# A change to a kernel

A Trainium2 kernel in raw Bass. Each change is traced through the code before it is run; then its result is given, and at the end why.

## The inputs

From the reference program:

~~~python
kernel_name = 'mk_gnn_resnorm_d2_gnn_r8_b1e5bc'
~~~

The reference program's inputs, by name, type and shape:

~~~text
x: float32 [6250, 128]
src: int32 [106250]
dst: int32 [106250]
edge_attr_64: float32 [106250, 64]
edge_weight: float32 [106250]
L0_gnn_w1: float32 [128, 128]
L0_gnn_w2: float32 [128, 128]
L0_gnn_a: float32 [1, 128]
L1_gnn_We1: float32 [64, 128]
L1_gnn_be1: float32 [128]
L1_gnn_We2: float32 [128, 128]
L1_gnn_be2: float32 [128]
L1_gnn_Wt: float32 [1, 128]
L1_gnn_bt: float32 [128]
L1_gnn_Wn1: float32 [256, 128]
L1_gnn_bn1: float32 [128]
L1_gnn_Wn2: float32 [128, 128]
L1_gnn_bn2: float32 [128]
~~~

## The kernel

This version passes the check below. Parts that the changes do not touch are left out, as marked.

~~~python
from contextlib import ExitStack
import concourse.bass as bass
from concourse import mybir
ALU = mybir.AluOpType
ACT = mybir.ActivationFunctionType
F32 = mybir.dt.float32
BF16 = mybir.dt.bfloat16
I32 = mybir.dt.int32
AX = mybir.AxisListType
P = 128
C = 128
NODES = 6250
EDGES = 106250
HEADS = 8
HC = C // HEADS
DC = HEADS + 1
EC = 64
NB = -(-NODES // P)
NCH = 7
NC = NB // NCH
QE = 512
NQ = -(-EDGES // QE)
QP = NQ // 2
TAIL = EDGES - (NQ - 1) * QE
GQ, GT = 3, 12
NG = -(-NQ // GQ)
RG = 4
LASTQ = NQ - (NG - 1) * GQ
W = 64
NP = 6400
HALO = 2
BT = GT + 2 * HALO
NO_NODE = 30000
BIG = float(2 ** 100)
EPS = 1e-5
NT = -(-EDGES // P)
RB = 4
assert NCH * NC == NB and 2 * QP == NQ and NQ % RB == 0
def is_int(v):
    return isinstance(v, int)
def need(eng, sem, value):
    if is_int(value) and value <= 0:
        return
    eng.wait_ge(sem, value)
def build(nc, x, src, dst, attr, ew, w1, w2, a, We1, be1, We2, be2, Wt, bt, Wn1, bn1, Wn2, bn2,
          hi_d, y_d, rel_d, scan_d, max_d, sum_d, agg_d, out):
    with ExitStack() as ctx:
        def sb(name, shape, dt=F32):
            return ctx.enter_context(nc.sbuf_tensor(name, shape, dt))
        def sem(name):
            return ctx.enter_context(nc.semaphore(name))
        T = sb("T", [P, 2 * NB, 3, C], BF16)
        acc = sb("acc", [P, 2, NP])
        L = sb("L", [P, RG, BT * HEADS])
        G = sb("G", [P, RG, GT * C])
# ... lines 56 to 59 left out
        V = sb("V", [P, GQ, QE])
        E = sb("E", [P, GQ, QE])
# ... lines 62 to 68 left out
        XM = sb("XM", [P, P])
        EXT = sb("EXT", [P, P])
        EXs = sb("EXs", [P, GT, DC])
        R64 = sb("R64", [P, NQ * 4])
        IDX = sb("IDX", [P, NQ * 4], I32)
# ... lines 74 to 84 left out
        cols = sb("cols", [P, 8])
# ... lines 86 to 88 left out
        wN1 = sb("wN1", [P, 2, C])
# ... lines 90 to 99 left out
        TF = T[:, :, :, :].rearrange("p b k c -> p (b k c)").bitcast(F32)
# ... lines 101 to 108 left out
        DR = V[0:QP, 0:2, :]
        DS = oh2[0:QP, 0:2 * QE].rearrange("p (k e) -> p k e", k=2)
# ... lines 111 to 123 left out
        LG = acc[:, :, :].rearrange("p k n -> p (k n)")
# ... lines 125 to 129 left out
        LB = msg[:, 0:HEADS * P].rearrange("p (h e) -> p h e", h=HEADS)
        LM = E[:, 0:2, :].rearrange("p k e -> p (k e)").rearrange("p (h e) -> p h e", h=HEADS)
# ... lines 132 to 136 left out
        CW = NCH * C
        def chunk_buffers(at):
            return [T2[:, (at + i) * CW:(at + i + 1) * CW].rearrange("p (b c) -> p b c", b=NCH) for i in range(2)]
        xc = chunk_buffers(0)
        xs = chunk_buffers(2)
        yS = chunk_buffers(4)
        x1T = T2[:, 6 * CW:7 * CW]
        T3 = T2[:, 7 * CW:2 * NB * C]
        Yb = T3[:, 0:RB * QE].rearrange("p (r c) -> p r c", r=RB)
        ewB = T3[:, RB * QE:2 * RB * QE].rearrange("p (r c) -> p r c", r=RB)
# ... lines 147 to 149 left out
        twS = G[:, 0, 0:QE]
# ... lines 151 to 156 left out
        ps = [ctx.enter_context(nc.psum_tensor(f"ps{i}", [P, 512], F32)) for i in range(8)]
# ... lines 158 to 209 left out
        s_m = {n: sem("mid_" + n) for n in ("gT", "dmax", "rd", "gat", "xs", "st", "mv", "ve", "sd", "rs", "nm",
                                            "x1", "xT", "xTc", "y", "ys", "cl")}
        s_mx = [sem(f"mid_x_loaded_{i}") for i in range(2)]
        s_yw = [sem(f"y_written_{i}") for i in range(2)]
        s_gy = [sem(f"y_gathered_{i}") for i in range(RB)]
        s_at = [sem(f"attributes_loaded_{i}") for i in range(RB)]
        s_ew = [sem(f"edge_weights_loaded_{i}") for i in range(RB)]
        s_b = {n: sem("edge_" + n) for n in ("at", "atc", "h1", "r1", "ef", "tw", "efs", "z", "zs", "h", "oh",
                                             "agg", "acc", "idx", "cl")}
# ... lines 219 to 239 left out
        def pair_of(pair, part, blocks):
            flat = T[:, :, :, :].rearrange("p b k c -> p b (k c)")
            if is_int(pair):
                return flat[:, 4 * pair:4 * pair + 2 * blocks:2, part * C:(part + 1) * C]
            return flat[:, bass.ds(4 * pair, blocks, 2), part * C:(part + 1) * C]
        def passed(eng, name):
            eng.sem_inc(s_passed[name], 1)
        def quads(g):
            return LASTQ if is_int(g) and g == NG - 1 else GQ
        def run_steps(eng, step):
            for g in range(RG):
                step(g, g % RG, g // RG)
            turns = (NG - 1 - RG) // RG - 1
            with eng.Fori(0, turns) as k:
                for i in range(RG):
                    step(RG * k + RG + i, i, k + 1)
            for g in range(RG + RG * turns, NG + 2):
                step(g, g % RG, g // RG)
        def stage(g, lag):
            if is_int(g):
                return g - lag if 0 <= g - lag < NG else None
            return g - lag
        def later(q, lag):
            if is_int(q):
                return q - lag if 0 <= q - lag < NQ else None
            return q - lag
        def slot(r, k, lag):
            d = r - lag
            return d % RB, k + d // RB
        def run_edges(eng, edge):
            for q in range(2 * RB):
                edge(q, q % RB, q // RB)
            with eng.Fori(2, NQ // RB - 1) as k:
                for r in range(RB):
                    edge(k * RB + r, r, k)
            for q in range(NQ - RB, NQ + 4):
                edge(q, q % RB, q // RB)
        @block.sync
        def _(sp):
            sp.dma_start(W12[:, 0:C], w1).then_inc(s_w, 16)
            sp.dma_start(W12[:, C:2 * C], w2).then_inc(s_w, 16)
            FB = NB - 1
# ... lines 282 to 301 left out
            for i, v in enumerate((a.rearrange("o c -> (o c)"), be1, be2, Wt.rearrange("o c -> (o c)"), bt)):
                sp.dma_start(cols[:, i:i + 1], v.rearrange("(c o) -> c o", o=1)).then_inc(s_col, 16)
            sp.dma_start(wE1[:, :], We1).then_inc(s_col, 16)
            sp.dma_start(wE2[:, :], We2).then_inc(s_col, 16)
            sp.dma_start(wN1[:, :, :], Wn1.rearrange("(k p) c -> p k c", p=P)).then_inc(s_col, 16)
            sp.dma_start(wN2[:, :], Wn2).then_inc(s_col, 16)
            sp.dma_start(bn1B[:, :], bn1.rearrange("(o c) -> o c", o=1).to_broadcast([P, C])).then_inc(s_col, 16)
# ... lines 309 to 345 left out
            with sp.Else():
                def step(g, s, n):
                    f = stage(g, 0)
                    if f is not None:
                        need(sp, s_ohT, GQ * (f - RG + 1))
                        cnt = quads(f) * QE
                        sp.dma_start(Dbc[:, s, 0:cnt],
                                     rel_d[bass.ds(f * (GQ * QE), cnt)].rearrange("(o e) -> o e", o=1)
                                     .to_broadcast([P, cnt])).then_inc(s_db[s], 16)
                        need(sp, s_lx, f - RG + 1)
                        passed(sp, "sp")
                        sp.dma_start(Dsc[:, s, :], bass.AP(scan_d.tensor, f * (GT * P), [[P, BT], [1, P + 1]])
                                     ).then_inc(s_ds[s], 16)
                run_steps(sp, step)
                sp.wait_ge(s_acc, 2 * NQ)
            def load_x(c):
                if c >= NC:
                    return
                need(sp, s_m["xs"], c - 1)
                b1 = min((c + 1) * NCH, FB)
                if b1 < (c + 1) * NCH:
                    sp.dma_start(xc[c % 2][0:NODES - FB * P, NCH - 1, :], x[FB * P:NODES, :]).then_inc(s_mx[c % 2], 16)
                sp.dma_start(xc[c % 2][:, 0:b1 - c * NCH, :],
                             x[c * CW:b1 * P, :].rearrange("(b p) c -> p b c", p=P)).then_inc(s_mx[c % 2], 16)
            load_x(0)
            load_x(1)
            for c in range(NC):
                sp.wait_ge(s_m["ys"], c + 1)
                sp.dma_start(y_d[c * CW:(c + 1) * CW, :].rearrange("(b p) c -> p b c", p=P),
                             yS[c % 2]).then_inc(s_yw[c % 2], 16)
                load_x(c + 2)
            with sp.If(sp.value_load(unusual[0:1, 0:1], min_val=0, max_val=4 * P) > 0):
                sp.wait_ge(s_m["cl"], 1)
                sp.dma_start(agg_d.rearrange("(p b) c -> p (b c)", p=P), accH[:, 0:NB * C]
                             ).then_inc(s_3["table"], 16)
                def load_tile(t, n):
                    sp.wait_ge(s_3["turn"], t + 1)
                    passed(sp, "sp")
                    sp.dma_start(at0[0:n, :], attr[bass.ds(t * P, n), :]).then_inc(s_3["at"], 16)
                    sp.dma_start(ew0[:, 0:n], ew[bass.ds(t * P, n)].rearrange("(o e) -> o e", o=1)
                                 .to_broadcast([P, n])).then_inc(s_3["ew"], 16)
                with sp.Fori(0, NT - 1) as t:
                    load_tile(t, P)
                load_tile(NT - 1, EDGES - (NT - 1) * P)
                sp.wait_ge(s_3["turn"], NT + 1)
                with sp.Fori(0, NB) as b:
# ... lines 392 to 394 left out
            with sp.Else():
                def load(q, r, last=False):
                    need(sp, s_b["at"], q - RB + 1)
                    need(sp, s_b["tw"], q - RB + 1)
                    if not last:
                        sp.dma_start(atB[:, r, :].rearrange("p (t c) -> p t c", c=EC),
                                     attr[bass.ds(q * QE, QE), :].rearrange("(t p) c -> p t c", p=P)).then_inc(s_at[r], 16)
                        sp.dma_start(ewB[:, r, :], ew[bass.ds(q * QE, QE)].rearrange("(o e) -> o e", o=1)
                                     .to_broadcast([P, QE])).then_inc(s_ew[r], 16)
                        return
                    full = TAIL // P
# ... lines 406 to 409 left out
                    sp.dma_start(atB[0:TAIL - full * P, r, full * EC:(full + 1) * EC],
                                 attr[e0 + full * P:EDGES, :]).then_inc(s_at[r], 16)
                    sp.dma_start(ewB[:, r, 0:TAIL], ew[e0:EDGES].rearrange("(o e) -> o e", o=1)
                                 .to_broadcast([P, TAIL])).then_inc(s_ew[r], 16)
                for q in range(RB):
                    load(q, q)
# ... lines 416 to 418 left out
                for q in range(NQ - RB, NQ):
                    load(q, q % RB, q == NQ - 1)
            for c in range(NC):
                sp.wait_ge(s_f["x1"], c + 1)
                b1 = min((c + 1) * NCH, FB)
                sp.dma_start(out[c * CW:b1 * P, :].rearrange("(b p) c -> p b c", p=P),
                             yS[c % 2][:, 0:b1 - c * NCH, :]).then_inc(s_out[c % 2], 16)
            last = yS[(NC - 1) % 2]
            sp.dma_start(out[FB * P:NODES, :], last[0:NODES - FB * P, NCH - 1, :]).then_inc(s_out[(NC - 1) % 2], 16)
            sp.wait_ge(s_out[0], 16 * ((NC + 1) // 2 + NC % 2))
            sp.wait_ge(s_out[1], 16 * (NC // 2 + 1 - NC % 2))
        @block.gpsimd
        def _(pool):
# ... lines 432 to 457 left out
                def gathered(row, table, k, done):
                    pool.indirect_dma_start(out=row, out_offset=None, in_=table,
                                            in_offset=bass.IndirectOffsetOnAxis(ap=idx[:, 0, k:k + 1], axis=0)
                                            ).then_inc(done, 16)
                def scattered(row, table, done):
                    pool.indirect_dma_start(out=table, out_offset=bass.IndirectOffsetOnAxis(ap=idx[:, 0, 1:2], axis=0),
                                            in_=row, in_offset=None).then_inc(done, 16)
# ... lines 465 to 490 left out
            with pool.Else():
                def step(g, s, n):
                    f = stage(g, 0)
                    if f is None:
                        return
                    pool.wait_ge(s_idx, f + 1)
                    need(pool, s_msg, f - RG + 1)
                    passed(pool, "pool")
                    for t in range(quads(f) * 4):
                        pool.indirect_dma_start(
                            out=G[:, s, t * C:(t + 1) * C], out_offset=None, in_=hi_d[:, :],
                            in_offset=bass.IndirectOffsetOnAxis(ap=idx[:, s, t:t + 1], axis=0)).then_inc(s_g[s][t // 4], 16)
                run_steps(pool, step)
            pool.wait_ge(s_yw[0], 16 * ((NC + 1) // 2))
            pool.wait_ge(s_yw[1], 16 * (NC // 2))
            with pool.If(pool.value_load(unusual[0:1, 0:1], min_val=0, max_val=4 * P) > 0):
                def gathered(row, table, k):
                    pool.indirect_dma_start(out=row, out_offset=None, in_=table,
                                            in_offset=bass.IndirectOffsetOnAxis(ap=idx[:, 0, k:k + 1], axis=0)
                                            ).then_inc(s_3["rows"], 16)
# ... lines 511 to 524 left out
                def gather_y(q, r):
                    pool.wait_ge(s_b["idx"], q + 1)
                    need(pool, s_b["zs"], q - RB + 1)
                    passed(pool, "pool")
                    for t in range(4):
                        pool.indirect_dma_start(
                            out=Yb[:, r, t * C:(t + 1) * C], out_offset=None, in_=y_d[:, :],
                            in_offset=bass.IndirectOffsetOnAxis(ap=idx[:, r, t:t + 1], axis=0)).then_inc(s_gy[r], 16)
# ... lines 533 to 537 left out
        U = ps[0:3]
# ... lines 539 to 541 left out
        def _(act):
# ... lines 543 to 547 left out
            def second_part(pair, r, blocks=2):
                act.wait_ge(s_hr, pair + 1)
                act.activation(pair_of(pair, 1, blocks), hjr[:, r, 0:blocks, :], ACT.Copy).then_inc(s_h2, 1)
            def first_parts(pair, r, k, blocks=2):
                act.wait_ge(s_hh, pair + 1)
                need(act, s_hw[r], 16 * k)
                src_ = ps[2 + r][:, 0:blocks * 2 * C].rearrange("p (b h c) -> p b h c", b=blocks, h=2)
                act.activation(hiS[:, r, 0:blocks, :], src_[:, :, 0, :], ACT.Copy).then_inc(s_hic, 1)
                act.activation(pair_of(pair, 0, blocks), src_[:, :, 1, :], ACT.Copy).then_inc(s_h1, 1)
# ... lines 557 to 567 left out
            def stage_idx(f, s):
                cnt = quads(f) * 4
                act.activation(idx[:, s, 0:cnt], IDX[:, bass.ds(f * GT, cnt)], ACT.Copy).then_inc(s_idx, 1)
            act.wait_ge(s_etc, 16)
            act.wait_ge(s_flag, 1)
            with act.If(act.value_load(unusual[0:1, 0:1], min_val=0, max_val=4 * P) > 0):
                def stage_rows(t, lists, done):
                    for k, rows in enumerate(lists):
                        ins = act.activation(idx[:, 0, k:k + 1], rows[:, bass.ds(t, 1)], ACT.Copy)
                    ins.then_inc(done, 1)
                with act.Fori(0, NT) as t:
# ... lines 579 to 582 left out
                    act.wait_ge(s_1["u"], t + 1)
                    act.activation(u3, ps[2][:, 0:P], ACT.Copy, scale=0.3).then_inc(s_1["v"], 1)
                    act.wait_ge(s_1["log"], t + 1)
                    act.activation(LG[:, bass.ds(t * HEADS, HEADS)], ps[3][:, 0:HEADS], ACT.Copy).then_inc(s_1["lc"], 1)
# ... lines 587 to 591 left out
            with act.Else():
                for f in range(RG):
                    stage_idx(f, f)
                def step(g, s, n):
                    f, b, p = stage(g, 0), stage(g, 1), stage(g, 2)
                    nq = quads(f) if f is not None else 0
                    def scaled(j):
                        if j >= nq:
                            return
                        act.wait_ge(s_u, f * GQ + j + 1)
                        need(act, s_lk, (f - 1) * GQ + j + 1)
                        act.activation(V[:, j, :], U[j][:, :], ACT.Copy, scale=0.3).then_inc(s_v, 1)
                    def keep(of, at, j):
                        if of is None or j >= quads(of):
                            return
                        act.wait_ge(s_log, of * GQ + j + 1)
                        logit = Lp[:, j * 32:(j + 1) * 32]
                        half = HALO * HEADS
                        if j == 0 and (not is_int(of) or of):
                            act.activation(L[:, (at - 1) % RG, BT * HEADS - half:BT * HEADS], logit[:, 0:half], ACT.Copy)
                        if j == GQ - 1:
                            act.activation(L[:, (at + 1) % RG, 0:half], logit[:, half:2 * half], ACT.Copy)
                        act.activation(L[:, at, half + j * 32:half + (j + 1) * 32], logit, ACT.Copy).then_inc(s_lc, 1)
# ... lines 615 to 621 left out
                    if b is not None:
                        act.wait_ge(s_lx, b + 1)
                        need(act, s_r4, b)
                        act.activation(link[:, :], LTp[:, P:2 * P + 1], ACT.Copy, scale=BIG).then_inc(s_mask, 1)
                    keep(b, (s - 1) % RG, 2)
                    scaled(1)
# ... lines 628 to 632 left out
                    if b is not None:
                        act.wait_ge(s_xm, b + 1)
                        need(act, s_ext, b)
                        act.activation(EXT[:, :], XM[:, :], ACT.Exp).then_inc(s_exp, 1)
                run_steps(act, step)
            def scale_rows(c, S, src_x, dst_x):
                act.wait_ge(S["nm"], c + 1)
                for i in range(NCH):
                    ins = act.activation(dst_x[:, i, :], src_x[:, i, :], ACT.Identity,
                                         bias=nm[:, c % 2, i:i + 1], scale=rs[:, c % 2, i:i + 1])
                ins.then_inc(S["x1"], 1)
            def deviation(c, S):
                act.wait_ge(S["ve"], c + 1)
                act.activation(sd[:, c % 2, :], ve[:, c % 2, :], ACT.Sqrt).then_inc(S["sd"], 1)
            for c in range(NC + 1):
                if c < NC:
                    deviation(c, s_m)
                if c >= 1:
                    act.wait_ge(s_m["xT"], c)
                    need(act, s_m["y"], c - 1)
                    act.activation(x1T[:, 0:512], ps[2][:, :], ACT.Copy).then_inc(s_m["xTc"], 1)
                    act.activation(x1T[:, 512:CW], ps[3][:, 0:CW - 512], ACT.Copy).then_inc(s_m["xTc"], 1)
                if c < NC:
                    scale_rows(c, s_m, xs[c % 2], X1[:, c * NCH:(c + 1) * NCH, :])
            with act.If(act.value_load(unusual[0:1, 0:1], min_val=0, max_val=4 * P) > 0):
                with act.Fori(0, NT) as t:
                    act.wait_ge(s_3["turn"], t + 1)
                    act.activation(idx[:, 0, 0:1], IDX[:, bass.ds(t, 1)], ACT.Copy)
                    act.activation(idx[:, 0, 1:2], DSTi[:, bass.ds(t, 1)], ACT.Copy).then_inc(s_3["idx"], 1)
                    act.wait_ge(s_3["h1"], t + 1)
                    act.activation(r1T, ps[2][:, 0:P], ACT.Relu, bias=cols[:, 1:2]).then_inc(s_3["r1"], 1)
                    act.wait_ge(s_3["ew"], 16 * (t + 1))
                    act.activation(twT, ew0, ACT.Sigmoid, bias=cols[:, 4:5], scale=cols[:, 3:4]).then_inc(s_3["tw"], 1)
                    act.wait_ge(s_3["zs"], t + 1)
                    act.activation(hR, zR, ACT.Relu).then_inc(s_3["h"], 1)
            with act.Else():
                def stage_b(q, r):
                    act.activation(idx[:, r, 0:4], IDX[:, bass.ds(q * 4, 4)], ACT.Copy).then_inc(s_b["idx"], 1)
                for q in range(RB):
                    stage_b(q, q)
                def edge(q, r, k):
                    z, e, h = later(q, 3), later(q, 2), later(q, 1)
                    if z is not None:
                        act.wait_ge(s_b["zs"], z + 1)
                        need(act, s_b["agg"], z)
                        act.activation(hS, zS, ACT.Relu).then_inc(s_b["h"], 1)
                        if not is_int(z) or z + RB < NQ:
                            stage_b(z + RB, (r - 3) % RB)
                    if e is not None:
                        rr, kk = slot(r, k, 2)
                        act.wait_ge(s_ew[rr], 16 * (kk + 1))
                        need(act, s_b["efs"], e)
                        act.activation(twS, ewB[:, rr, :], ACT.Sigmoid, bias=cols[:, 4:5],
                                       scale=cols[:, 3:4]).then_inc(s_b["tw"], 1)
                    if h is not None:
                        act.wait_ge(s_b["h1"], h + 1)
                        need(act, s_b["ef"], h)
                        act.activation(r1S, ps[1][:, :], ACT.Relu, bias=cols[:, 1:2]).then_inc(s_b["r1"], 1)
                run_edges(act, edge)
            for c in range(NC):
                deviation(c, s_f)
                need(act, s_out[c % 2], 16 * (c // 2))
                scale_rows(c, s_f, xs[c % 2], yS[c % 2])
        @block.vector
        def _(dve):
            steps = [0]
            def settled(ins):
                steps[0] += 1
                ins.then_inc(s_own, 1)
                dve.wait_ge(s_own, steps[0])
# ... lines 703 to 717 left out
            dve.wait_ge(s_col, 16 * 11)
            dve.tensor_scalar(Aw[:, :], Aw[:, :], cols[:, 0:1], None, ALU.mult)
            dve.wait_ge(s_row, 16)
            settled(dve.tensor_scalar(tabR[:, :], baseR[:, :], -W, None, ALU.bitwise_and))
# ... lines 722 to 749 left out
            def remainder(pair, r, blocks=2):
                dve.wait_ge(s_h1, pair + 1)
                hj = ps[2 + r][:, 0:blocks * 2 * C].rearrange("p (b h c) -> p b h c", b=blocks, h=2)[:, :, 1, :]
                dve.tensor_tensor(hjr[:, r, 0:blocks, :], hj, pair_of(pair, 0, blocks),
                                  ALU.subtract).then_inc(s_hr, 1)
            def third_part(pair, r, blocks=2):
                dve.wait_ge(s_h2, pair + 1)
                dve.tensor_tensor(pair_of(pair, 2, blocks), hjr[:, r, 0:blocks, :], pair_of(pair, 1, blocks),
                                  ALU.subtract).then_inc(s_h3, 1)
# ... lines 759 to 788 left out
                def spread_destination(t, S):
                    dve.wait_ge(S["turn"], t + 1)
                    dve.tensor_copy(Dc, DSTf[:, bass.ds(t, 1)].to_broadcast([P, P])).then_inc(S["dc"], 1)
                    dve.wait_ge(S["dc"], t + 1)
                    dve.wait_ge(S["dt"], t + 1)
# ... lines 794 to 834 left out
                def block_onehot(f, s, n, j):
                    if j == 0:
                        dve.wait_ge(s_db[s], 16 * (n + 1))
                    need(dve, s_u, (f - 1) * GQ + j + 1)
                    dve.tensor_scalar(ohT[:, j, :], Dbc[:, s, j * QE:(j + 1) * QE], pF[:, 0:1], None,
                                      ALU.is_equal).then_inc(s_ohT, 1)
# ... lines 841 to 846 left out
                    def leaky(j):
                        if j >= nq:
                            return
                        dve.wait_ge(s_v, f * GQ + j + 1)
                        need(dve, s_log, (f - 1) * GQ + j + 1)
                        dve.tensor_tensor(E[:, j, :], U[j][:, :], V[:, j, :], ALU.max).then_inc(s_lk, 1)
                    def add(j):
                        if p is None or j >= quads(p):
                            return
                        dve.wait_ge(s_agg, p * GQ + j + 1)
                        need(dve, s_acc, 2 * (p * GQ + j))
                        base = dve.value_load(baseR[0:1, bass.ds(p * GQ + j, 1)], min_val=0, max_val=NODES - 1)
                        w_ = acc[:, 0, bass.ds(base, W)]
                        dve.tensor_tensor(w_, AG[j % 2][:, 0:W], w_, ALU.add).then_inc(s_acc, 1)
                        w_ = accD[:, bass.ds(base, W)]
                        dve.tensor_tensor(w_, AG[j % 2][0:DC, W:2 * W], w_, ALU.add).then_inc(s_acc, 1)
                    def nxt(j):
                        if j < nxq:
                            block_onehot(nx, (s + 1) % RG, n + (s + 1) // RG, j)
# ... lines 866 to 911 left out
            def moments(c, S):
                dve.wait_ge(S["xs"], c + 1)
                for i in range(NCH):
                    ins = dve.bn_stats(st[:, i, :], xs[c % 2][:, i, :])
                ins.then_inc(S["st"], 1)
                dve.wait_ge(S["st"], c + 1)
                need(dve, S["x1"], c - 1)
                for i in range(NCH):
                    ins = dve.bn_aggr(mv[:, c % 2, i, :], st[:, i, :])
                ins.then_inc(S["mv"], 1)
                dve.wait_ge(S["mv"], c + 1)
                dve.tensor_scalar(ve[:, c % 2, :], mv[:, c % 2, :, 1], EPS, None, ALU.add).then_inc(S["ve"], 1)
            def factors(c, S):
                dve.wait_ge(S["sd"], c + 1)
                dve.reciprocal(rs[:, c % 2, :], sd[:, c % 2, :]).then_inc(S["rs"], 1)
                dve.wait_ge(S["rs"], c + 1)
                dve.scalar_tensor_tensor(out=nm[:, c % 2, :], in0=mv[:, c % 2, :, 0], scalar=-1.0,
                                         in1=rs[:, c % 2, :], op0=ALU.mult, op1=ALU.mult).then_inc(S["nm"], 1)
            BANKS = ((0, 4), (4, NCH - 4))
            for c in range(NC + 1):
                if c < NC:
                    dve.wait_ge(s_m["gT"], c + 1)
                    dve.tensor_scalar(rd[:, :, :],
                                      ps[6][:, 0:NCH * DC].rearrange("p (b h) -> p b h", h=DC)[:, :, 1:DC],
                                      1e-30, None, ALU.max).then_inc(s_m["dmax"], 1)
                    dve.wait_ge(s_m["dmax"], c + 1)
                    dve.reciprocal(rd[:, :, :], rd[:, :, :]).then_inc(s_m["rd"], 1)
                    dve.wait_ge(s_m["rd"], c + 1)
                    need(dve, s_m["x1"], c - 1)
                    for k, (b0, n) in enumerate(BANKS):
                        ins = dve.tensor_tensor(
                            xs[c % 2][:, b0:b0 + n, :].rearrange("p b (h c) -> p (b h) c", c=HC),
                            ps[k][:, 0:n * C].rearrange("p (a c) -> p a c", c=HC),
                            rd[:, b0:b0 + n, :].rearrange("p b h -> p (b h)").unsqueeze(2)
                            .to_broadcast([P, n * HEADS, HC]), ALU.mult)
                    ins.then_inc(s_m["gat"], 1)
                    dve.wait_ge(s_m["gat"], c + 1)
                    dve.wait_ge(s_mx[c % 2], 16 * (c // 2 + 1) + 16 * (c == NC - 1))
                    dve.tensor_tensor(xs[c % 2], xs[c % 2], xc[c % 2], ALU.add).then_inc(s_m["xs"], 1)
                    moments(c, s_m)
                if c >= 1:
                    dve.wait_ge(s_m["y"], c)
                    need(dve, s_yw[(c - 1) % 2], 16 * ((c - 1) // 2))
                    for k, (b0, n) in enumerate(BANKS):
                        ins = dve.tensor_tensor(yS[(c - 1) % 2][:, b0:b0 + n, :],
                                                ps[4 + k][:, 0:n * C].rearrange("p (b c) -> p b c", b=n),
                                                bn1B[:, :].unsqueeze(1).to_broadcast([P, n, C]), ALU.add)
                    ins.then_inc(s_m["ys"], 1)
                if c < NC:
                    factors(c, s_m)
            dve.memset(accH, 0.0).then_inc(s_m["cl"], 1)
            dve.wait_ge(s_m["cl"], 1)
            with dve.If(dve.value_load(unusual[0:1, 0:1], min_val=0, max_val=4 * P) > 0):
                with dve.Fori(0, NT) as t:
                    spread_destination(t, s_3)
                    dve.tensor_scalar(same, ps[1][:, 0:P], Dc[:, 0:1], None, ALU.is_equal).then_inc(s_3["same"], 1)
                    dve.wait_ge(s_3["t"], t + 1)
                    dve.tensor_copy(atT, ps[0][0:EC, 0:P]).then_inc(s_3["tc"], 1)
                    dve.wait_ge(s_3["ef"], t + 1)
                    dve.wait_ge(s_3["tw"], t + 1)
                    dve.scalar_tensor_tensor(out=efT, in0=ps[3][:, 0:P], scalar=cols[:, 2:3], in1=twT,
                                             op0=ALU.add, op1=ALU.mult).then_inc(s_3["efs"], 1)
                    dve.wait_ge(s_3["z"], t + 1)
                    dve.wait_ge(s_3["rows"], 32 * (t + 1))
# ... lines 976 to 983 left out
            with dve.Else():
                def edge(q, r, k):
                    g4, z, e = later(q, 4), later(q, 3), later(q, 2)
                    t = later(q, 0)
                    if g4 is not None:
                        dve.wait_ge(s_b["agg"], g4 + 1)
                        need(dve, s_b["acc"], g4)
                        base = dve.value_load(baseR[0:1, bass.ds(g4, 1)], min_val=0, max_val=NODES - 1)
                        w_ = accH[:, bass.ds(base, W)]
                        dve.tensor_tensor(w_, ps[4][:, 0:W], w_, ALU.add).then_inc(s_b["acc"], 1)
                    if z is not None:
                        rr, kk = slot(r, k, 3)
                        dve.wait_ge(s_gy[rr], 64 * (kk + 1))
                        dve.wait_ge(s_b["z"], z + 1)
                        need(dve, s_b["h"], z)
                        dve.tensor_tensor(zS, ps[3][:, :], Yb[:, rr, :], ALU.add).then_inc(s_b["zs"], 1)
                        need(dve, s_b["agg"], z)
                        dve.tensor_tensor(ohB.rearrange("p (t n) -> p t n", n=W),
                                          iotaF[:, :].unsqueeze(1).to_broadcast([P, 4, W]),
                                          R64[:, bass.ds(z * 4, 4)].unsqueeze(2).to_broadcast([P, 4, W]),
                                          ALU.is_equal).then_inc(s_b["oh"], 1)
                    if e is not None:
                        dve.wait_ge(s_b["ef"], e + 1)
                        dve.wait_ge(s_b["tw"], e + 1)
                        need(dve, s_b["z"], e)
                        dve.scalar_tensor_tensor(out=efS, in0=ps[2][:, :], scalar=cols[:, 2:3], in1=twS,
                                                 op0=ALU.add, op1=ALU.mult).then_inc(s_b["efs"], 1)
                    if t is not None:
                        dve.wait_ge(s_b["at"], t + 1)
                        need(dve, s_b["h1"], t)
                        dve.tensor_copy(atS, ps[0][0:EC, :]).then_inc(s_b["atc"], 1)
                    if is_int(q) and q == NQ - 2:
                        dve.wait_ge(s_b["tw"], NQ - RB)
                        dve.memset(atB[:, RB - 1, :], 0.0)
                        dve.memset(ewB[:, RB - 1, :], 0.0).then_inc(s_b["cl"], 1)
                run_edges(dve, edge)
            for c in range(NC + 1):
                if c < NC:
                    dve.wait_ge(s_f["o"], c + 1)
                    need(dve, s_f["x1"], c - 1)
# ... lines 1024 to 1032 left out
        def _(pe):
            pe.wait_ge(s_c, 5)
            pe.wait_ge(s_x, 16 * (NC + 1))
            for c in range(NC):
                need(pe, s_xtc, 2 * c)
# ... lines 1038 to 1042 left out
            for i in range(16):
                lst, k, j = i // 8, i // 4 % 2, i % 4
                need(pe, s_etc, i - 1)
                pe.transpose(ps[6 + i % 2][:, 0:QP], (DR, S4)[lst][:, k, j * P:(j + 1) * P],
                             ident[0:QP, 0:QP]).then_inc(s_et, 1)
            pe.wait_ge(s_xtc, 2 * NC)
            pe.wait_ge(s_fill, 10)
            pe.wait_ge(s_w, 32)
# ... lines 1051 to 1060 left out
            pe.wait_ge(s_odd_q, 1)
            pe.matmul(ps[0][0:1, 0:1], odd[0:QP, 3:4], iotaF[0:QP, 1:2], start=True, stop=True).then_inc(s_odd_s, 1)
            pe.wait_ge(s_flag, 1)
            with pe.If(pe.value_load(unusual[0:1, 0:1], min_val=0, max_val=4 * P) > 0):
                pe.wait_ge(s_pre["ones"], 1)
                pe.wait_ge(s_pre["base"], 1)
                pe.matmul(ps[0][:, 0:NQ], ones, baseF, start=True, stop=True).then_inc(s_pre["dst"], 1)
                def turn_destination(t, S):
                    pe.wait_ge(S["dc"], t + 1)
                    passed(pe, "pe")
                    pe.transpose(ps[1][:, 0:P], Dc, ident[:, :]).then_inc(S["dt"], 1)
                with pe.Fori(0, NT) as t:
# ... lines 1073 to 1080 left out
                    pe.matmul(ps[2][:, 0:P], W12[:, C:2 * C], xRT, start=False, stop=True,
                              skip_group_check=True).then_inc(s_1["u"], 1)
                    pe.wait_ge(s_1["e"], t + 1)
                    passed(pe, "pe")
                    pe.matmul(ps[3][:, 0:HEADS], uM, Aw[:, :], start=True, stop=True).then_inc(s_1["log"], 1)
                    pe.wait_ge(s_1["lb"], t + 1)
                    passed(pe, "pe")
# ... lines 1088 to 1090 left out
                with pe.Fori(0, NT) as t:
# ... lines 1092 to 1094 left out
                    passed(pe, "pe")
                    pe.matmul(ps[0][:, 0:C + DC], same, R, start=True, stop=True).then_inc(s_2["sum"], 1)
                with pe.Fori(0, NB) as b:
                    pe.wait_ge(s_2["loaded"], 16 * (b + 1))
# ... lines 1099 to 1103 left out
            with pe.Else():
                def step(g, s, n):
                    f, b, p = stage(g, 0), stage(g, 1), stage(g, 2)
                    nq = quads(f) if f is not None else 0
                    def sums(j):
# ... lines 1109 to 1119 left out
                        for part in range(3):
                            ins = pe.matmul(U[j][:, :], flatT[:, bass.ds(col + part * C, C)], ohT[:, j, :],
                                            start=False, stop=(part == 2), skip_group_check=True)
                        ins.then_inc(s_u, 1)
                    def logits(of, j):
                        if of is None or j >= quads(of):
                            return
                        pe.wait_ge(s_lk, of * GQ + j + 1)
                        need(pe, s_lc, of * GQ + j)
                        for i in range(4):
                            c0 = j * 32 + i * HEADS
                            ins = pe.matmul(Lp[:, c0:c0 + HEADS], E[:, j, i * P:(i + 1) * P], Aw[:, :],
                                            start=True, stop=True)
                        ins.then_inc(s_log, 1)
                    def aggregate(j):
# ... lines 1135 to 1156 left out
                    if b is not None:
                        pe.wait_ge(s_ds[bs], 16 * (bn_ + 1))
                        need(pe, s_xm, b)
                        pe.matmul(LTp[:, P:2 * P + 1], X16[:, :], Dsc[:, bs, :], start=True, stop=True).then_inc(s_lx, 1)
                    logits(b, 2)
                    sums(1)
# ... lines 1163 to 1170 left out
                    if b is not None:
                        pe.wait_ge(s_r1, b + 1)
                        need(pe, s_msg, b)
                        pe.matmul(shp[:, 0:1], down[:, :], R1[:, P - 1:P], start=True, stop=True).then_inc(s_sh1, 1)
                    logits(f, 1)
                    aggregate(1)
                    if b is not None:
                        pe.wait_ge(s_r3, b + 1)
                        pe.matmul(shp[:, 1:2], up[:, :], R3[:, 0:1], start=True, stop=True).then_inc(s_sh2, 1)
                    aggregate(2)
                pe.wait_ge(s_tab, 1)
                pe.wait_ge(s_odd, 32)
                flatT = T[:, :, :, :].rearrange("p b k c -> p (b k c)")
                run_steps(pe, step)
                pe.wait_ge(s_acc, 2 * NQ)
            def bank(first, i):
                return ps[first + i // 4][:, (i % 4) * P:(i % 4 + 1) * P]
            for c in range(NC + 1):
                if c < NC:
                    need(pe, s_m["gat"], c)
                    for i in range(NCH):
                        n0 = (c * NCH + i) * P
                        pe.transpose(bank(0, i), accH[:, n0:n0 + P], ident[:, :])
                        ins = pe.matmul(ps[6][:, i * DC:(i + 1) * DC], accD[:, n0:n0 + P], ident[0:DC, 0:DC],
                                        start=True, stop=True)
                    ins.then_inc(s_m["gT"], 1)
                if c >= 1:
                    pe.wait_ge(s_m["x1"], c)
                    need(pe, s_m["xTc"], 2 * (c - 1))
                    for i in range(NCH):
                        ins = pe.transpose(bank(2, i), X1[:, (c - 1) * NCH + i, :], ident[:, :])
                    ins.then_inc(s_m["xT"], 1)
                    pe.wait_ge(s_m["xTc"], 2 * c)
                    need(pe, s_m["ys"], c - 1)
                    for i in range(NCH):
                        ins = pe.matmul(bank(4, i), x1T[:, i * C:(i + 1) * C], wN1[:, 0, :], start=True, stop=True)
                    ins.then_inc(s_m["y"], 1)
            with pe.If(pe.value_load(unusual[0:1, 0:1], min_val=0, max_val=4 * P) > 0):
                with pe.Fori(0, NT) as t:
                    turn_destination(t, s_3)
                    pe.wait_ge(s_3["at"], 16 * (t + 1))
                    passed(pe, "pe")
                    pe.transpose(ps[0][0:EC, 0:P], at0, ident[:, :]).then_inc(s_3["t"], 1)
                    pe.wait_ge(s_3["tc"], t + 1)
                    passed(pe, "pe")
                    pe.matmul(ps[2][:, 0:P], wE1[:, :], atT, start=True, stop=True).then_inc(s_3["h1"], 1)
                    pe.wait_ge(s_3["r1"], t + 1)
                    passed(pe, "pe")
                    pe.matmul(ps[3][:, 0:P], wE2[:, :], r1T, start=True, stop=True).then_inc(s_3["ef"], 1)
                    pe.wait_ge(s_3["efs"], t + 1)
                    passed(pe, "pe")
                    pe.matmul(ps[4][:, 0:C], efT, wN1[:, 1, :], start=True, stop=True).then_inc(s_3["z"], 1)
                    pe.wait_ge(s_3["same"], t + 1)
                    pe.wait_ge(s_3["h"], t + 1)
                    passed(pe, "pe")
                    pe.matmul(ps[5][:, 0:C], same, hR, start=True, stop=True).then_inc(s_3["sum"], 1)
                with pe.Fori(0, NB) as b:
                    pe.wait_ge(s_3["loaded"], 16 * (b + 1))
# ... lines 1229 to 1231 left out
            with pe.Else():
                def edge(q, r, k):
                    g4, z, e, h, t = (later(q, lag) for lag in (4, 3, 2, 1, 0))
                    if g4 is not None:
                        pe.wait_ge(s_b["h"], g4 + 1)
                        pe.wait_ge(s_b["oh"], g4 + 1)
                        need(pe, s_b["acc"], g4)
                        for i in range(4):
                            ins = pe.matmul(ps[4][:, 0:W], hS[:, i * C:(i + 1) * C], ohB[:, i * W:(i + 1) * W],
                                            start=(i == 0), stop=(i == 3))
                        ins.then_inc(s_b["agg"], 1)
                    if z is not None:
                        pe.wait_ge(s_b["efs"], z + 1)
                        need(pe, s_b["zs"], z)
                        for i in range(4):
                            ins = pe.matmul(ps[3][:, i * C:(i + 1) * C], efS[:, i * P:(i + 1) * P], wN1[:, 1, :],
                                            start=True, stop=True)
                        ins.then_inc(s_b["z"], 1)
                    if e is not None:
                        pe.wait_ge(s_b["r1"], e + 1)
                        need(pe, s_b["efs"], e)
                        pe.matmul(ps[2][:, :], wE2[:, :], r1S, start=True, stop=True).then_inc(s_b["ef"], 1)
                    if h is not None:
                        pe.wait_ge(s_b["atc"], h + 1)
                        need(pe, s_b["r1"], h)
                        pe.matmul(ps[1][:, :], wE1[:, :], atS, start=True, stop=True).then_inc(s_b["h1"], 1)
                    if t is not None:
                        last = is_int(t) and t == NQ - 1
                        pe.wait_ge(s_at[r], 16 * (k + 1) + 16 * last)
                        need(pe, s_b["atc"], t)
                        passed(pe, "pe")
                        for i in range(4):
                            ins = pe.transpose(ps[0][0:EC, i * P:(i + 1) * P], atB[:, r, i * EC:(i + 1) * EC],
                                               ident[:, :])
                        ins.then_inc(s_b["at"], 1)
                run_edges(pe, edge)
                pe.wait_ge(s_b["acc"], NQ)
            for c in range(NC):
                need(pe, s_f["xs"], c - 1)
                for i in range(NCH):
# ... lines 1272 to 1275 left out
_INS = ["x", "src", "dst", "edge_attr_64", "edge_weight", "L0_gnn_w1", "L0_gnn_w2", "L0_gnn_a", "L1_gnn_We1",
        "L1_gnn_be1", "L1_gnn_We2", "L1_gnn_be2", "L1_gnn_Wt", "L1_gnn_bt", "L1_gnn_Wn1", "L1_gnn_bn1",
        "L1_gnn_Wn2", "L1_gnn_bn2"]
def kernel(**inputs):
# ... lines 1280 to 1284 left out
    for name in _INS:
        v = np.ascontiguousarray(inputs[name])
        arrays[f"in_{name}"] = v
        args.append(nc.dram_tensor(f"in_{name}", v.shape, mybir.dt.from_np(v.dtype), kind="ExternalInput").ap())
    hi_d = nc.dram_tensor("hi_rows", (NB * P, C), F32, kind="Internal").ap()
    y_d = nc.dram_tensor("y_rows", (NB * P, C), F32, kind="Internal").ap()
    rel_d = nc.dram_tensor("block_destinations", (NQ * QE,), BF16, kind="Internal").ap()
    scan_d = nc.dram_tensor("scan_destinations", (HALO * P + NQ * QE + 16 * P,), F32, kind="Internal").ap()
    out = nc.dram_tensor("out", (NODES, C), F32, kind="ExternalOutput").ap()
    max_d = nc.dram_tensor("segment_maxima", (NB * P, HEADS), F32, kind="Internal").ap()
    sum_d = nc.dram_tensor("attention_sums", (NB * P, C + DC), F32, kind="Internal").ap()
    agg_d = nc.dram_tensor("message_sums", (NB * P, C), F32, kind="Internal").ap()
# ... lines 1297 to 1300 left out
~~~

## The check

Each version is built for the chip and then run in the instruction-level simulator with its race detector on. The run must end, and the outputs must be finite and agree with the reference within bounds. A version can fail by a data race, a semaphore race, a deadlock, NaN or inf, wrong values, a read of memory that it has not written, or a refusal by the build. The simulator fills memory that was never written with NaN and refuses most reads of bytes that still belong to an earlier tile. The race detector takes semaphore waits and drains, with what follows from them, as order. Queue order serves between TensorE's matmuls and transposes, except in the row-tile case below; on another engine it does not order a compute instruction's write after an earlier compute instruction's read, whatever the distance. It also counts as data races, when nothing orders them, two engines on one PSUM bank and 32-partition quadrant, reads included; two matmuls from different row tiles of one tiling mode into one bank and quadrant; and two Pool instructions in which different Q7 cores both read or both write the same 16 partitions, the cores being counted from each operand's start partition. A wait on an engine's compute instruction covers its earlier compute instructions. Most reads of SBUF or PSUM bytes last written under another tensor's name are refused, padding included.

## Change 1, to the kernel above

~~~diff
--- before.py
+++ after.py
@@ -645,14 +645,13 @@
                 act.wait_ge(S["ve"], c + 1)
                 act.activation(sd[:, c % 2, :], ve[:, c % 2, :], ACT.Sqrt).then_inc(S["sd"], 1)
             for c in range(NC + 1):
-                if c < NC:
-                    deviation(c, s_m)
                 if c >= 1:
                     act.wait_ge(s_m["xT"], c)
                     need(act, s_m["y"], c - 1)
                     act.activation(x1T[:, 0:512], ps[2][:, :], ACT.Copy).then_inc(s_m["xTc"], 1)
                     act.activation(x1T[:, 512:CW], ps[3][:, 0:CW - 512], ACT.Copy).then_inc(s_m["xTc"], 1)
                 if c < NC:
+                    deviation(c, s_m)
                     scale_rows(c, s_m, xs[c % 2], X1[:, c * NCH:(c + 1) * NCH, :])
             with act.If(act.value_load(unusual[0:1, 0:1], min_val=0, max_val=4 * P) > 0):
                 with act.Fori(0, NT) as t:
@@ -672,18 +671,18 @@
                     stage_b(q, q)
                 def edge(q, r, k):
                     z, e, h = later(q, 3), later(q, 2), later(q, 1)
+                    if e is not None:
+                        rr, kk = slot(r, k, 2)
+                        act.wait_ge(s_ew[rr], 16 * (kk + 1))
+                        need(act, s_b["efs"], e)
+                        act.activation(twS, ewB[:, rr, :], ACT.Sigmoid, bias=cols[:, 4:5],
+                                       scale=cols[:, 3:4]).then_inc(s_b["tw"], 1)
                     if z is not None:
                         act.wait_ge(s_b["zs"], z + 1)
                         need(act, s_b["agg"], z)
                         act.activation(hS, zS, ACT.Relu).then_inc(s_b["h"], 1)
                         if not is_int(z) or z + RB < NQ:
                             stage_b(z + RB, (r - 3) % RB)
-                    if e is not None:
-                        rr, kk = slot(r, k, 2)
-                        act.wait_ge(s_ew[rr], 16 * (kk + 1))
-                        need(act, s_b["efs"], e)
-                        act.activation(twS, ewB[:, rr, :], ACT.Sigmoid, bias=cols[:, 4:5],
-                                       scale=cols[:, 3:4]).then_inc(s_b["tw"], 1)
                     if h is not None:
                         act.wait_ge(s_b["h1"], h + 1)
                         need(act, s_b["ef"], h)
@@ -928,7 +927,7 @@
                 dve.scalar_tensor_tensor(out=nm[:, c % 2, :], in0=mv[:, c % 2, :, 0], scalar=-1.0,
                                          in1=rs[:, c % 2, :], op0=ALU.mult, op1=ALU.mult).then_inc(S["nm"], 1)
             BANKS = ((0, 4), (4, NCH - 4))
-            for c in range(NC + 1):
+            for c in range(NC + 2):
                 if c < NC:
                     dve.wait_ge(s_m["gT"], c + 1)
                     dve.tensor_scalar(rd[:, :, :],
@@ -949,11 +948,11 @@
                     dve.wait_ge(s_mx[c % 2], 16 * (c // 2 + 1) + 16 * (c == NC - 1))
                     dve.tensor_tensor(xs[c % 2], xs[c % 2], xc[c % 2], ALU.add).then_inc(s_m["xs"], 1)
                     moments(c, s_m)
-                if c >= 1:
-                    dve.wait_ge(s_m["y"], c)
-                    need(dve, s_yw[(c - 1) % 2], 16 * ((c - 1) // 2))
+                if c >= 2:
+                    dve.wait_ge(s_m["y"], c - 1)
+                    need(dve, s_yw[c % 2], 16 * ((c - 2) // 2))
                     for k, (b0, n) in enumerate(BANKS):
-                        ins = dve.tensor_tensor(yS[(c - 1) % 2][:, b0:b0 + n, :],
+                        ins = dve.tensor_tensor(yS[c % 2][:, b0:b0 + n, :],
                                                 ps[4 + k][:, 0:n * C].rearrange("p (b c) -> p b c", b=n),
                                                 bn1B[:, :].unsqueeze(1).to_broadcast([P, n, C]), ALU.add)
                     ins.then_inc(s_m["ys"], 1)
@@ -1185,7 +1184,7 @@
                 pe.wait_ge(s_acc, 2 * NQ)
             def bank(first, i):
                 return ps[first + i // 4][:, (i % 4) * P:(i % 4 + 1) * P]
-            for c in range(NC + 1):
+            for c in range(NC + 2):
                 if c < NC:
                     need(pe, s_m["gat"], c)
                     for i in range(NCH):
@@ -1194,17 +1193,18 @@
                         ins = pe.matmul(ps[6][:, i * DC:(i + 1) * DC], accD[:, n0:n0 + P], ident[0:DC, 0:DC],
                                         start=True, stop=True)
                     ins.then_inc(s_m["gT"], 1)
-                if c >= 1:
+                if c >= 2:
+                    pe.wait_ge(s_m["xTc"], 2 * (c - 1))
+                    need(pe, s_m["ys"], c - 2)
+                    for i in range(NCH):
+                        ins = pe.matmul(bank(4, i), x1T[:, i * C:(i + 1) * C], wN1[:, 0, :], start=True, stop=True)
+                    ins.then_inc(s_m["y"], 1)
+                if 1 <= c <= NC:
                     pe.wait_ge(s_m["x1"], c)
                     need(pe, s_m["xTc"], 2 * (c - 1))
                     for i in range(NCH):
                         ins = pe.transpose(bank(2, i), X1[:, (c - 1) * NCH + i, :], ident[:, :])
                     ins.then_inc(s_m["xT"], 1)
-                    pe.wait_ge(s_m["xTc"], 2 * c)
-                    need(pe, s_m["ys"], c - 1)
-                    for i in range(NCH):
-                        ins = pe.matmul(bank(4, i), x1T[:, i * C:(i + 1) * C], wN1[:, 0, :], start=True, stop=True)
-                    ins.then_inc(s_m["y"], 1)
             with pe.If(pe.value_load(unusual[0:1, 0:1], min_val=0, max_val=4 * P) > 0):
                 with pe.Fori(0, NT) as t:
                     turn_destination(t, s_3)
~~~

### Trace

1. The hunks, in order.
 - ACT mid loop: `deviation(c, s_m)` moves below the two `x1T` copies. It touches `sd`, `ve`, `x1T`, ps[2], ps[3] and the semaphores ve, sd, xT, xTc, y.
 - ACT `edge`: the Sigmoid block for lag 2 moves above the Relu block for lag 3. It touches `twS`, `ewB`, `hS`, `zS`, `idx` and s_ew, tw, efs, zs, agg, h, idx.
 - DVE mid loop: the range becomes `NC + 2`, so c = 0..8.
 - DVE `yS` add: it runs from c >= 2 for chunk c-2. It touches ps[4], ps[5], `yS[c % 2]`, y, s_yw and ys.
 - PE mid loop: the range becomes `NC + 2`.
 - PE: the `wN1` matmuls run from c >= 2 for chunk c-2 and stand before the transposes, which are held to 1 <= c <= 7. This touches ps[2] to ps[5], `x1T`, xTc, ys, y, x1 and xT.

2. Constants: NB = 49, NCH = 7, NC = 7, NQ = 208, RB = 4, FB = 48, CW = 896.

3. ACT mid loop. Does the later `deviation` hold up DVE? At c=0 ACT waits ve >= 1, gives sd = 1, waits nm >= 1, and gives x1 = 1. At c=1 ACT waits xT >= 1, has no y wait (value 0), writes `x1T`, and gives xTc = 2. It then waits ve >= 2 and gives sd = 2. DVE's `factors(1)` waits sd >= 2, so it now depends on PE's xT = 1. PE at c=1 needs gat >= 1, gives gT = 2, waits x1 >= 1 and gives xT = 1. None of these needs DVE beyond its c=0 work, so no cycle arises here.

4. Is `x1T`, a single buffer, still protected? ACT's write at c=2 waits `need(act, s_m["y"], c - 1)`, which is y >= 1. The matmuls that read chunk 0 out of `x1T` raise y to 1 in PE's c=2, after `pe.wait_ge(s_m["xTc"], 2 * (c - 1))`, which is xTc >= 2. PE's y = 1 stands before its wait on x1 >= 2, so ACT at c=2 finds it. In the middle, at c=5, PE waits xTc >= 8 (ACT at c=4) and gives y = 4. ACT at c=5 needs y >= 4. The last pass is PE c=8: xTc >= 14, from ACT c=7, then y = 7. The buffer is ordered both ways.

5. The PSUM banks. The transposes into ps[2] and ps[3] at PE c need xTc >= 2(c-1), so the previous copies have finished reading. The matmuls into ps[4] and ps[5] for chunk c-2 need ys >= c-2, so the previous add has been read out: at c=3, ys >= 1. Both cases are closed by those waits.

6. The DVE counts. For chunk c-2 the add waits y >= c-1: c=2 asks for 1 and c=8 asks for 7. The buffer parity (c-2) % 2 equals c % 2. The s_yw need is 16*((c-2)//2): 0 at c=2 and c=3, 16 at c=4, 48 at c=8. SP's writes on parity 0 before chunk 6 are those of chunks 0, 2 and 4, which make 48. The arithmetic is right.

7. Who else waits on ys? SP does:
 `sp.wait_ge(s_m["ys"], c + 1)`, then the store of `yS[c % 2]`, then `load_x(c + 2)`.
 Before that loop, SP issues only `load_x(0)` and `load_x(1)`. In `load_x(0)` b1 = min(7, 48) = 7, so a single DMA raises s_mx[0] to 16. In `load_x(1)` b1 = 14, so s_mx[1] reaches 16. `load_x(2)` is issued only after SP has seen ys >= 1.

8. Does DVE deliver ys = 1 before it needs chunk 2 of x? The DVE trips by hand:
 - c=0: gT >= 1; gat = 1; `dve.wait_ge(s_mx[c % 2], 16 * (c // 2 + 1) + 16 * (c == NC - 1))` asks s_mx[0] >= 16, which is met. xs = 1, then moments and factors(0). No add.
 - c=1: gT >= 2; gat = 2; s_mx[1] >= 16 is met; xs = 2; moments(1). The add was guarded by `c >= 1` before and now is not run. factors(1) passes by step 3.
 - c=2: gT >= 3, which PE gives after gat >= 2. `need(dve, s_m["x1"], c - 1)` asks x1 >= 1, which is met. xs[0] is multiplied and gat = 3. Then the wait asks s_mx[0] >= 16 * (1 + 1) = 32.

 s_mx[0] stands at 16. The missing 16 come from `load_x(2)`. SP issues it after ys >= 1. The first ys increment is the `ins.then_inc(s_m["ys"], 1)` of DVE's c=2 block, which stands after this very wait in DVE's program.

9. Can anything else raise s_mx[0] or ys? `s_mx` is the pair `mid_x_loaded_0/1`, and its printed increments are both inside `load_x`. The extra DMA for the partial block applies only when b1 < (c+1)*7, which is chunk 6. The increment of ys is printed once, in the DVE mid loop. SP's path from `load_x(1)` to the loop is printed in full, and nothing there loads chunk 2 early. In the old order, DVE c=1 performed the chunk 0 add after moments(1), giving ys = 1 ahead of the c=2 wait; that relation is what the lag removes.

10. The state at the stop. DVE waits s_mx[0] >= 32. SP waits ys >= 1. PE at c=2 has given gT = 3, y = 1 and xT = 2 (x1 >= 2 comes from factors(1) and ACT c=1). At c=3 it meets gat >= 3, gives gT = 4, and sees xTc >= 4 from ACT c=2. Then `need(pe, s_m["ys"], c - 2)` asks ys >= 1, and PE stops. ACT at c=2 has copied `x1T` and waits ve >= 3, which moments(2) would give. Pool waits s_yw[0] >= 64. Every engine is blocked, on every schedule, since no wait depends on timing.

11. Does a race come earlier? Up to the stop the moved accesses are `sd[:, c % 2]` for c = 0 and 1 (separate slots, each after its ve) and the `x1T` and PSUM accesses of steps 4 and 5, all ordered. Some buffer definitions are left out, yet the order between those phases is not changed before the stop. The left-out parts named kernel, load, step, sums and aggregate belong to other phases or are not altered.

12. The edge hunk, briefly, although it lies behind the stop. At q, ACT's Sigmoid for e = q-2 needs efs >= q-2; that is edge q-3, produced by DVE in `edge(q-1)`. The Relu for z = q-3 waits zs >= q-2, produced by DVE in `edge(q)` ahead of its own wait on tw. With q=4: efs >= 2 and zs >= 2. DVE's zs = 2 needs s_gy, z >= 2 and h >= 1, none of them blocked by the Sigmoid. At q = 206 DVE waits tw >= 204, long reached. This reordering brings no cycle.

13. Weighing: the fault is certain and is met at the third chunk of the mid phase: DVE holds back ys = 1 behind s_mx[0] >= 32, while SP holds back that load behind ys >= 1. The forecast is a deadlock.

Verdict before the run: it deadlocks (chance of passing: 2 in 100).

### Result

The version deadlocked.

~~~text
DeadlockException: Deadlock detected!
simulate(): machine quiescent with 49 timeline(s) still parked — deadlock:
  core 0 I-1161: parked on SemWait { wait: SyncWait { sync_type: semaphore, id: 191, ant_name: Some("y_written_0"), wait_mode: sem_ge_imm, wait_value: Some(64), wait_reg: None }, receive_overhead_ns: 8 }
  core 0 I-2061: parked on SemWait { wait: SyncWait { sync_type: semaphore, id: 179, ant_name: Some("mid_ve"), wait_mode: sem_ge_imm, wait_value: Some(3), wait_reg: None }, receive_overhead_ns: 8 }
  core 0 I-314: parked on SemWait { wait: SyncWait { sync_type: semaphore, id: 187, ant_name: Some("mid_ys"), wait_mode: sem_ge_imm, wait_value: Some(1), wait_reg: None }, receive_overhead_ns: 0 }
  core 0 I-4418: parked on SemWait { wait: SyncWait { sync_type: semaphore, id: 189, ant_name: Some("mid_x_loaded_0"), wait_mode: sem_ge_imm, wait_value: Some(32), wait_reg: None }, receive_overhead_ns: 7 }
[cut]
~~~

## Trying a fix

Steps 7 to 9 found this fault. I-4418 is DVE at mid_x_loaded_0 >= 32, I-314 SP at mid_ys >= 1, I-2061 ACT at mid_ve >= 3; Pool holds y_written_0 >= 64. The print is cut. `load_x(c + 2)` must come before SP's ys wait; its own xs wait guards `xc`.

~~~diff
--- before.py
+++ after.py
@@ -371,8 +371,8 @@
             load_x(1)
             for c in range(NC):
+                load_x(c + 2)
                 sp.wait_ge(s_m["ys"], c + 1)
                 sp.dma_start(y_d[c * CW:(c + 1) * CW, :].rearrange("(b p) c -> p b c", p=P),
                              yS[c % 2]).then_inc(s_yw[c % 2], 16)
-                load_x(c + 2)
             with sp.If(sp.value_load(unusual[0:1, 0:1], min_val=0, max_val=4 * P) > 0):
                 sp.wait_ge(s_m["cl"], 1)
~~~

At SP's c=0, `load_x(2)` needs only xs >= 1, which DVE gives at c=0, so s_mx[0] reaches 32 and DVE's c=2 can give ys = 1. Later chunks follow alike: xs >= c+1 precedes each load and protects its `xc` slot. Counts stay the same, with 80 for chunk 6. The ring PE, ACT, DVE closes through c=8. The remaining risk is an alias in left-out definitions or the swapped edge blocks, and it looks small. Chance of passing: 91 in 100.

The patched version passed the check.

The patched version passed the same check; it was not run on a chip. The patch cures the cycle and gives up nothing printed: each ys increment already follows the xs increment that the moved load awaits. The cause's "must come before SP's ys wait" is too strong: by the code, DVE's add ahead of its `s_mx` wait would also break the cycle. The moved `deviation` and Sigmoid were not tested alone.

## Why change 1 failed

The deciding rule comes from the code: each queue holds its wait ahead of the increment that the other needs. In the passing kernel the same SP order was safe, because DVE added chunk 0 in trip c=1, before it needed chunk 2. A chip would hang too (not run); the Trainium skill's page on debugging hangs lists unsatisfiable semaphore waits as a cause.

The trace in hindsight. The forecast was right. Step 8 decided it, with step 7 supplying SP's side. The message confirms four waits of step 10: those of DVE, SP, ACT and Pool. PE's stop at ys >= 1 follows from the code, but the printed message is cut before it could show it. The patched version keeps the one-trip lag, the later `deviation` and the moved Sigmoid, so its pass agrees with steps 3 to 6 and 12. Step 11 partly rests on left-out buffer definitions, without effect on the verdict.

To carry over. When a consumer stage is delayed by one loop trip, check whether another queue issues a later load only after that stage's increment, and whether the delayed stage now stands behind the wait for that load.
